# A change to a kernel

A Trainium2 kernel in raw Bass. Each change is traced through the code before it is run; then its result is given, and at the end why.

## The inputs

From the reference program:

~~~python
kernel_name = 'mk_conv_preact_d4_conv_nchw8_r4_adc212'
~~~

The reference program's inputs, by name, type and shape:

~~~text
x: float32 [2, 8, 256, 256]
L0_conv_w1: float32 [8, 256, 1024]
L0_conv_b1: float32 [8, 1024]
L0_conv_w2: float32 [8, 1024, 256]
L0_conv_b2: float32 [8, 256]
L1_conv_weight: float32 [8, 8, 3, 3]
L1_conv_bias: float32 [8]
L2_conv_w1: float32 [8, 256, 1024]
L2_conv_b1: float32 [8, 1024]
L2_conv_w2: float32 [8, 1024, 256]
L2_conv_b2: float32 [8, 256]
L3_conv_w1: float32 [8, 256, 1024]
L3_conv_b1: float32 [8, 1024]
L3_conv_w2: float32 [8, 1024, 256]
L3_conv_b2: float32 [8, 256]
~~~

## The kernel

This version passes the check below. Parts that the changes do not touch are left out, as marked.

~~~python
from contextlib import ExitStack
import concourse.bass as bass
import concourse.mybir as mybir
F32 = mybir.dt.float32
F32R = mybir.dt.float32r
ALU = mybir.AluOpType
ACT = mybir.ActivationFunctionType
AX = mybir.AxisListType
B, C, N, D, H = 2, 8, 256, 256, 1024
PART = 128
DC = D // PART
NC = N // PART
TOK = B * N
HT = H // PART
NPAIR = C // 2
LAYERS = 3
EXPERTS = LAYERS * C
BCOLS = C * HT + C * DC
GN_EPS = 1e-5
RING = 4
GROUPS = 2
SPAN = PART // GROUPS
SQUARE = 32
NSQ = PART // SQUARE
KS = 3
ROWS = PART // C
OUTR = ROWS - (KS - 1)
NBLK = -(-D // OUTR)
DP = OUTR * (NBLK - 1) + ROWS
NP = N + 2
TILES = -(-NBLK // 2)
CRING, HRING = 4, 3
BEHIND = 4
BANKS = 3
BOTH = tuple(range(B))
HALVED = (C - 1, C)
PASSES = [(E, bs) for E in range(EXPERTS) for bs in (((0,), (1,)) if E in HALVED else (BOTH,))]
UNITS = HT * len(PASSES)
FINAL = len(PASSES) - 1
def pass_of(E, b):
    return next(p for p, (e, bs) in enumerate(PASSES) if e == E and b in bs)
def first_pass(E):
    return pass_of(E, 0)
def last_pass(E):
    return pass_of(E, B - 1)
def unit(p, t):
    return HT * p + t
def halved(p):
    return len(PASSES[p][1]) == 1
def width(p):
    return N * len(PASSES[p][1])
SPLITS = [(p, b) for p, (E, bs) in enumerate(PASSES) for b in bs]
def split_no(p, b):
    return SPLITS.index((p, b))
def evicted_by(p):
    return DC * (p + 1)
PA, PB, PC, PD = (pass_of(E, b) for E in HALVED for b in range(B))
def split_steps():
    at = {}
    for p, b in SPLITS[2:]:
        if p == PD:
            at[unit(PC, 6)] = (p, b)
        elif p != PC:
            at[unit(p - 1, (4 if p == 2 else 2) + 2 * b)] = (p, b)
    return at
AHEAD = 2
def chunk(E, k):
    return (0, 1, 4, 2, 3, 5, 6, 7)[k] if E == 0 else k
def split_by(E, k):
    return 8 * E + [chunk(E, i) for i in range(8)].index(k) + 1
def weight_steps():
    at = {0: [(0, 2)], 1: [(0, 3), (0, 4)], 2: [(0, 5), (0, 6)], 3: [(0, 7)]}
    for E in range(1, EXPERTS):
        p = first_pass(E) - 1
        steps = [unit(p, t) for t in range(HT)]
        if E == 1:
            steps = [3, 4, 4, 5, 5, 6, 7, 7]
        elif E == C:
            steps = [unit(q, t) for q in (PA, PB) for t in (1, 3, 5, 7)]
        elif E == C + 1:
            steps = [unit(PC, 7)] + [unit(PD, t) for t in range(1, 8)]
        for k, u in enumerate(steps):
            at.setdefault(u, []).append((E, k))
    return at
SPLIT_AT = split_steps()
WEIGHTS_AT = weight_steps()
TURNS = (9, 11, 13, 15, 25, 27, 29, 31)
READ_BACK = {5: (0,), 6: (1, 2), 7: (3,), 8: (4, 5)}
LAST = dict(evict=0, sums=1, aggregate=1, mean=3, eps=5, scale=6)
FIRST = dict(sums=13, aggregate=13, mean=14, eps=15, scale=16, split=17, round=18)
def usual(p, sums):
    return dict(sums=sums, aggregate=unit(p, 1), mean=unit(p, 3), variance=unit(p, 5), eps=unit(p, 6), scale=unit(p, 7))
JOBS = [
    ((0,), BOTH, -1, {}),
    ((2,), BOTH, -1, dict(aggregate=7, mean=8, variance=10, eps=10, scale=11)),
    ((4,), BOTH, -1, usual(2, {4: unit(2, 0)})),
    ((6,), BOTH, -1, usual(4, {6: unit(4, 0)})),
    ((0, 2, 4), BOTH, 0, usual(PA, {0: unit(3, 0), 2: unit(5, 0), 4: unit(PA, 0)})),
    ((6,), (0,), 0, dict(early=unit(PA, 6), sums={6: unit(PB, 2)}, aggregate=unit(PB, 2), mean=unit(PB, 3),
                         variance=unit(PB, 4), eps=unit(PB, 4), scale=unit(PB, 5))),
    ((6,), (1,), 0, dict(early=unit(PB, 6))),
    ((0,), (0,), 0.5, {}),
    ((0,), (1,), 0.5, dict(sums={0: unit(PC, 2)}, aggregate=unit(PC, 2), mean=unit(PC, 4), variance=unit(PC, 5),
                           eps=unit(PC, 5), scale=unit(PC, 5))),
    ((2,), BOTH, 0.5, usual(PD, {2: unit(PD, 0)})),
    ((4, 6), BOTH, 0.5, usual(pass_of(10, 0), {6: unit(pass_of(9, 0), 4), 4: unit(pass_of(10, 0), 0)})),
    ((0, 2, 4), BOTH, 1, dict(sums={0: unit(pass_of(11, 0), 0), 2: unit(pass_of(13, 0), 0),
                                    4: unit(pass_of(14, 0), 3)},
                              aggregate=unit(pass_of(14, 0), 4), mean=unit(pass_of(14, 0), 5),
                              variance=unit(pass_of(14, 0), 6), eps=unit(pass_of(14, 0), 7),
                              scale=unit(pass_of(15, 0), 0))),
    ((6,), BOTH, 1, usual(pass_of(20, 0), {6: unit(pass_of(20, 0), 0)})),
]
SECOND_SUMS = 3
SECOND_TURN = 3
PAIRS = 3
NJOBS = len(JOBS)
LAST_CONV_JOB = {b: max(J for J, (_, bs, of, _) in enumerate(JOBS) if of == 0 and b in bs) for b in range(B)}
LAST_JOB = LAST_CONV_JOB[B - 1]
FIRST_JOB = LAST_JOB + 1
def jobs_at(stage, u):
    return [J for J, job in enumerate(JOBS) if job[3].get(stage) == u]
def made_by(E):
    return (-1, 0.5, 1)[E // C]
def place(of):
    return (-1, 0, 0.5, 1).index(of)
def job_of(E, b):
    e = E % C
    return next(J for J, job in enumerate(JOBS) if job[2] == made_by(E) and e - e % 2 in job[0] and b in job[1])
def weighed(J):
    return sum(len(job[0]) * len(job[1]) for job in JOBS[:J])
def rows_back(k):
    d, end = OUTR * k, min(OUTR * (k + 1), D)
    j = 1
    parts = []
    while d < end:
        n = min(end, (d // SPAN + 1) * SPAN) - d
        parts.append((j, n, d // PART, d % PART // SPAN, d % SPAN))
        d, j = d + n, j + n
    return parts
PIECES_BACK = sum(len(rows_back(k)) for k in range(NBLK))
def blocks(q):
    b, i = divmod(q, TILES)
    first = 4 * (i // 2) + i % 2
    return b, slice(first, min(first + 3, NBLK), 2)
def blocks_in(q):
    own = blocks(q)[1]
    return range(own.start, own.stop, own.step)
def tile_width(q):
    return len(blocks_in(q))
assert sorted(k for q in range(TILES) for k in blocks_in(q)) == list(range(NBLK))
def build(nc, x, w1, b1, w2, b2, cw, cb, out):
    x1_dram = nc.dram_tensor("x1_scratch", (C, DP, TOK), F32, kind="Internal").ap()
    with ExitStack() as ctx:
        def sb(name, shape, dt=F32, where=ctx):
            return where.enter_context(nc.sbuf_tensor(name, shape, dt))
        def bank(name):
            return ctx.enter_context(nc.psum_tensor(name, [PART, 512], F32))
        def sem(name):
            return ctx.enter_context(nc.semaphore(name))
# ... lines 161 to 163 left out
        XT = sb("XT", [PART, DC, C, B, N])
        W1raw = sb("W1raw", [PART, DC, H])
        W2raw = sb("W2raw", [PART, HT, D])
# ... lines 167 to 170 left out
        XN = sb("XN", [PART, DC, B, N])
        Xh = sb("Xh", [PART, 2, DC, B, N], F32R)
        Xl = sb("Xl", [PART, 2, DC, B, N], F32R)
        ident = sb("ident", [PART, PART])
# ... lines 175 to 177 left out
        bias1_rows = sb("bias1_rows", [C * HT, LAYERS, PART])
# ... lines 179 to 182 left out
        BN = sb("BN", [PART, NPAIR, B, 2, 6])
        MV = sb("MV", [PART, PAIRS, B, 2])
        DM = sb("DM", [PART, PAIRS, B])
        SQ = sb("SQ", [PART, PAIRS, B])
        Q = sb("Q", [PART, PAIRS, B])
        VE = sb("VE", [PART, PAIRS, B])
        NEG = sb("NEG", [PART, LAYERS + 1, NPAIR, 2, B])
        RS = sb("RS", [PART, LAYERS + 1, NPAIR, B])
        CST = sb("CST", [PART, B])
        shift = sb("shift", [PART, NPAIR])
        shifted = sb("shifted", [PART, C, NPAIR])
        CB = sb("CB", [PART, C, B])
# ... lines 195 to 216 left out
        BAND = sb("BAND", [PART, KS, ROWS, C], F32R)
        sb("spare_mid", [PART, 320])
        with ExitStack() as use:
            NAT = sb("NAT", [PART, NPAIR, B, 2, NC, D], F32, use)
        with ExitStack() as use:
            XFIN = sb("XFIN", [PART, 2, DC, B, N], F32, use)
            OUTT = sb("OUTT", [PART, B, NC * D], F32, use)
        XC = sb("XC", [PART, B, NBLK, NP])
        HR = sb("HR", [PART, 2, TOK])
# ... lines 226 to 228 left out
        ACC = [[bank(f"ACC_{i}_{m}") for m in range(DC)] for i in range(2)]
        STAT = bank("STAT")
        TR = bank("TR")
        ROT = [ACC[1][0], ACC[1][1], ACC[0][0], ACC[0][1]]
        x_first = [sem(f"x_first{i}") for i in range(2 * B)]
# ... lines 234 to 237 left out
        w1_in, w2_in, bias_in, conv_in = sem("w1_in"), sem("w2_in"), sem("bias_in"), sem("conv_in")
# ... lines 239 to 241 left out
        bias_moved, bias_tr, bias1_t, bias2_t = sem("bias_moved"), sem("bias_tr"), sem("bias1_t"), sem("bias2_t")
        bn_done, mv_done, mean_mm, dm_done = sem("bn_done"), sem("mv_done"), sem("mean_mm"), sem("dm_done")
# ... lines 244 to 246 left out
        whi, wlo = sem("whi"), sem("wlo")
# ... lines 248 to 259 left out
        x2_in = [sem(f"x2_in{b}") for b in range(B)]
# ... lines 261 to 264 left out
        def wait(eng, s, value):
            if value > 0:
                eng.wait_ge(s, value)
        def of_job(J, t):
            es, bs, _, _ = JOBS[J]
            return t[:, 0:len(es), bs[0]:bs[-1] + 1]
        def stat(J, i):
            return of_job(J, STAT[:, PAIRS * B * i:PAIRS * B * (i + 1)].rearrange("p (k b) -> p k b", b=B))
        def kept(J, t):
            es, bs, of, _ = JOBS[J]
            return t[:, place(of), es[0] // 2:es[0] // 2 + len(es)]
        def acc(p, m):
            return ACC[p % 2][m][:, 0:width(p)]
        def conv_bank(q):
            return (ACC[PC % 2] + [TR])[q % BANKS]
        def w1_loaded(E):
            return 16 * min(E, C - 1) + 16 * GROUPS * max(E + 1 - C, 0)
        def w2_columns(w, E):
            return w.rearrange("p t (c g i) -> p (t c) g i", c=DC, g=GROUPS)
        def w2_stored(w, E):
            if E < C or E == EXPERTS - 1:
                return w2_columns(w, E)
            return w.rearrange("p t (c i g) -> p (t c) g i", c=DC, g=GROUPS)
        def bank_of(i):
            return ROT[i % 4 if i < 6 else i % 2]
        def evacuated(i):
            return (in_evac_dve, i // 2 - 2) if i % 2 == 0 else (in_evac_act, i // 2 + 3)
        def stored(e):
            return 16 * NSQ * e
        def same_slot(p):
            E, bs = PASSES[p]
            return [pass_of(E - 2, b) for b in bs] if E >= 2 else []
        @block.sync
        def _(sp):
            def load_second(e):
                for b in range(B):
                    sp.dma_start(NAT[:, 1, b, e], x[b, 2 + e].rearrange("(c p) d -> p c d", p=PART)
                                 ).then_inc(x_second[e], 16)
            def load_squares(g, e):
                for b in range(B):
                    for k in range(NSQ):
                        own = x[b, 2 * g + e, 0, SQUARE * k:SQUARE * (k + 1)]
                        runs = bass.AP(tensor=own.tensor, offset=own.offset,
                                       ap=[[N // SQUARE * D, SQUARE], [PART, N // SQUARE * DC], [1, SQUARE]])
                        sp.dma_start(NAT[SQUARE * k:SQUARE * (k + 1), g, b, e].rearrange("p c d -> p (c d)")
                                     .rearrange("p (a r) -> p a r", r=SQUARE), runs).then_inc(x_in[g], 16)
            def load_biases():
                for f in range(LAYERS):
                    sp.dma_start(bias1_rows[:, f, :], b1[f].rearrange("e (t p) -> (e t) p", p=PART)).then_inc(bias_in, 16)
                    sp.dma_start(bias2_rows[C * DC * f:C * DC * (f + 1)], b2[f].rearrange("e (c p) -> (e c) p", p=PART)
                                 ).then_inc(bias_in, 16)
            def load_w1(E):
                f, e = divmod(E, C)
                wait(sp, wlo, split_by(E - 1, 3) if E else 0)
                if f == 0:
                    sp.dma_start(W1raw[:], w1[f][e].rearrange("(c p) h -> p c h", p=PART)).then_inc(w1_in, 16)
                    return
                for g in range(GROUPS):
                    sp.dma_start(W1raw[g:PART:GROUPS], w1[f][e].rearrange("(c g i) h -> g i c h", g=GROUPS, i=SPAN)[g]
                                 ).then_inc(w1_in, 16)
            def load_w2(E):
                f, e = divmod(E, C)
                wait(sp, wlo, 8 * E)
                sp.dma_start(W2raw[:], w2[f][e].rearrange("(t p) d -> p t d", p=PART)).then_inc(w2_in, 16)
            for e in range(2):
                sp.dma_start(NAT[:, 0, 0, e], x[0, e].rearrange("(c p) d -> p c d", p=PART)).then_inc(x_first[B * e], 16)
            for hh in range(2):
                sp.dma_start(W1raw[:, :, 512 * hh:512 * hh + 512],
                             w1[0][0][:, 512 * hh:512 * hh + 512].rearrange("(c p) h -> p c h", p=PART)
                             ).then_inc(w1_first[hh], 16)
                if hh == 0:
                    load_biases()
                    for i in range(2 * B):
                        sp.wait_ge(x_first[i], 16)
                    load_second(0)
                sp.dma_start(W2raw[:, HT // 2 * hh:HT // 2 * (hh + 1)],
                             w2[0][0][H // 2 * hh:H // 2 * (hh + 1)].rearrange("(t p) d -> p t d", p=PART)
                             ).then_inc(w2_first[hh], 16)
            load_second(1)
            load_w1(1)
            load_w2(1)
            load_squares(2, 0)
            load_w1(2)
            load_squares(2, 1)
            load_w2(2)
            def load_conv():
                for i in range(C):
                    sp.dma_start(conv_rep[i:PART:C], cw[:, i].rearrange("o a b -> o (a b)").unsqueeze(0)
                                 .broadcast_to([ROWS, C, KS * KS])).then_inc(conv_in, 16)
                sp.dma_start(conv_out[:], cw.rearrange("o i a b -> o (i a b)").unsqueeze(0)
                             .broadcast_to([ROWS, C, C * KS * KS])).then_inc(conv_in, 16)
                sp.dma_start(conv_bias[:], cb.unsqueeze(0).broadcast_to([PART, C])).then_inc(conv_in, 16)
            def store_x1(e, bs, done):
                sp.wait_ge(evicted, evicted_by(pass_of(e, bs[-1])))
                cols = slice(bs[0] * N, (bs[-1] + 1) * N)
                rows = x1_dram[e, :, cols].rearrange("r (b n) -> r b n", n=N)
                for i, b in enumerate(bs):
                    sp.dma_start(rows[1:D + 1, i].rearrange("(c p) n -> p c n", p=PART), XT[:, :, e, b]
                                 ).then_inc(done, 16)
                    sp.dma_start(rows[D + 1:DP, i], XT[PART - 1:PART, DC - 1, e, b].unsqueeze(1)
                                 .broadcast_to([1, DP - D - 1, N])).then_inc(done, 16)
                sp.dma_start(rows[0:1], XT[0:1, 0, e, bs[0]:bs[-1] + 1]).then_inc(done, 16)
            def load_xc(e, bs, stored, value, done):
                if e == 0:
                    sp.wait_ge(in_turned, B * C // 2)
                sp.wait_ge(stored, value)
                for b in bs:
                    first = x1_dram[e, 0:ROWS, b * N:(b + 1) * N]
                    windows = bass.AP(tensor=first.tensor, offset=first.offset,
                                      ap=[[TOK, ROWS], [OUTR * TOK, NBLK], [1, N]])
                    sp.dma_start(XC[e:PART:C, b, :, 1:N + 1], windows).then_inc(done, 16)
            def give_back(q):
                b, own = blocks(q)
                sp.wait_ge(cadded, q + 1)
                for j, n, c, g, i in rows_back(own.start):
                    sp.dma_start(XT[GROUPS * i + g:GROUPS * (i + n):GROUPS, c, :, b],
                                 XC[j * C:(j + n) * C, b, own.start, 1:N + 1]).then_inc(x2_in[b], 16)
            for E in range(3, C + 1):
                store_x1(E - 3, BOTH, x1_out)
# ... lines 384 to 436 left out
        def _(pool):
            nc.gpsimd.memset(ident[:], 0.0).then_inc(diag_zero, 1)
            nc.gpsimd.memset(ones_mean[:], 1.0 / PART).then_inc(consts, 1)
            nc.gpsimd.memset(half[:], -0.5).then_inc(consts, 1)
# ... lines 441 to 453 left out
            def rstd(J):
                es, bs, of, _ = JOBS[J]
                pool.wait_ge(ve_done, J + 1)
                nc.gpsimd.tensor_tensor(kept(J, RS)[:, :, bs[0]:bs[-1] + 1], of_job(J, VE), of_job(J, half), ALU.pow
                                        ).then_inc(rs_done, 1)
            def double_edges(b):
                pool.wait_ge(xc_in, 16 * B * (C - 1))
                pool.wait_ge(xc_last[b], 16)
                nc.gpsimd.tensor_copy(XC[:, b, :, 0:1], XC[:, b, :, 1:2]).then_inc(pads, 1)
                nc.gpsimd.tensor_copy(XC[:, b, :, NP - 1:NP], XC[:, b, :, N:N + 1]).then_inc(pads, 1)
                pool.wait_ge(pads, 2 + 2 * b)
            for J in range(NJOBS):
                rstd(J)
                if J == 0:
                    pool.wait_ge(bias_in, 16 * 2 * LAYERS)
                    nc.gpsimd.tensor_copy(bias2_apart[:].rearrange("r (i g) -> r g i", g=GROUPS),
                                          bias2_rows[:].rearrange("r (g i) -> r g i", g=GROUPS)).then_inc(bias_moved, 1)
# ... lines 471 to 474 left out
        def _(act):
            def x_evac(i):
                e, b = divmod(i, B)
                act.wait_ge(in_tr, i + 1)
                src = bank_of(i)
                nc.scalar.activation(XT[:, :, e, b], src[:].rearrange("p (c n) -> p c n", c=DC), ACT.Copy
                                     ).then_inc(in_evac_act, 1)
            def w_hi(E, k):
                par, free = E % 2, HT * (last_pass(E - 2) + 1) if E >= 2 else 0
                k = chunk(E, k)
                if k < 4:
                    hh, c = divmod(k, DC)
                    if E == 0:
                        act.wait_ge(w1_first[hh], 16)
                    else:
                        act.wait_ge(w1_in, w1_loaded(E))
                    wait(act, g1_done, free)
                    at = slice(hh * 512, hh * 512 + 512)
                    dst, src = W1h[:, par, c, at], W1raw[:, c, at]
                else:
                    if E == 0:
                        act.wait_ge(w2_first[(k - 4) // 2], 16)
                    else:
                        act.wait_ge(w2_in, 16 * E)
                    wait(act, g2_done, free)
                    at = slice(2 * (k - 4), 2 * (k - 4) + 2)
                    dst, src = w2_stored(W2h[:, par, at], E), w2_columns(W2raw[:, at], E)
                nc.scalar.activation(dst, src, ACT.Copy).then_inc(whi, 1)
            def x_hi(p, b):
                E = PASSES[p][0]
                par = E % 2
                act.wait_ge(xn_done, split_no(p, b) + 1)
                if E >= 2:
                    act.wait_ge(g1_done, HT * (pass_of(E - 2, b) + 1))
                nc.scalar.activation(Xh[:, par, :, b], XN[:, :, b], ACT.Copy).then_inc(xhi, 1)
            def gelu(u):
# ... lines 511 to 514 left out
                wait(act, hlo, u - 1)
                act_of_layer = ACT.Gelu if f == LAYERS - 1 else ACT.Gelu_apprx_tanh
                col = HT * e + t
                nc.scalar.activation(HR[:, u % 2, 0:n], G1[u % 2][:, 0:n], act_of_layer,
# ... lines 519 to 523 left out
            def conv_high(q):
                b, own = blocks(q)
                w = tile_width(q)
                if q == 0:
                    act.wait_ge(prep, 5 + KS + KS * (KS + 2))
                if q % TILES == 0:
                    act.wait_ge(pads, 2 + 2 * b)
                    act.wait_ge(cst_done, 2 + 2 * b)
                wait(act, conv_mm, q - HRING + 1)
                nc.scalar.activation(Ch[:, q % HRING, 0:w], XC[:, b, own], ACT.Copy, scale=CST[:, b:b + 1]
                                     ).then_inc(chi, 1)
            def give_back(q):
                b, own = blocks(q)
                if tile_width(q) < 2:
                    return
                act.wait_ge(cadded, q + 1)
                for j, n, c, g, i in rows_back(blocks_in(q)[-1]):
                    nc.scalar.dma_start(XT[GROUPS * i + g:GROUPS * (i + n):GROUPS, c, :, b],
                                        XC[j * C:(j + n) * C, b, blocks_in(q)[-1], 1:N + 1]).then_inc(x2_in[b], 16)
            for e in range(2):
                nc.scalar.dma_start(NAT[:, 0, 1, e], x[1, e].rearrange("(c p) d -> p c d", p=PART)
                                    ).then_inc(x_first[B * e + 1], 16)
            act.wait_ge(consts, 2)
            nc.scalar.activation(gelu_table[:], half[:, 0], ACT.Gelu_apprx_tanh)
            for i in range(4):
                x_evac(i)
            for k in range(2):
                w_hi(0, k)
            x_hi(0, 0)
            act.wait_ge(bias_tr, LAYERS)
            nc.scalar.activation(BT1[:], TR[:, 0:LAYERS * C * HT].rearrange("p (f c) -> p f c", f=LAYERS), ACT.Copy
                                 ).then_inc(bias1_t, 1)
            x_evac(4)
            act.wait_ge(bias1_t, 1)
            for u in range(UNITS):
                p, t = divmod(u, HT)
                E = PASSES[p][0]
                if u == unit(PC, 0):
                    for q in range(B * TILES):
                        conv_high(q)
                        if q >= BEHIND:
                            give_back(q - BEHIND)
                        if q == FIRST["round"]:
                            x_hi(PC, 0)
                    for q in range(B * TILES - BEHIND, B * TILES):
                        give_back(q)
                gelu(u)
                for weight in WEIGHTS_AT.get(u, ()):
                    w_hi(*weight)
                if u in SPLIT_AT:
                    x_hi(*SPLIT_AT[u])
                if u == SECOND_TURN:
                    x_evac(6)
            act.wait_ge(final_done, 1)
            act.wait_ge(out_st[0], stored(C - 1))
            nc.scalar.activation(OUTT[:, 0], ACC[FINAL % 2][0][:], ACT.Copy
                                 ).then_inc(out_evac, 1)
        @block.vector
        def _(dve):
            def x_evac(i):
                e, b = divmod(i, B)
                dve.wait_ge(in_tr, i + 1)
                nc.vector.tensor_copy(XT[:, :, e, b], bank_of(i)[:].rearrange("p (c n) -> p c n", c=DC)
                                      ).then_inc(in_evac_dve, 1)
            def turn_in(g, i):
                e, b = divmod(i, B)
                if i == 0:
                    dve.wait_ge(x_in[g], 16 * 2 * B * NSQ)
                src = NAT[:, g, b, e].rearrange("p c d -> p (c d)").rearrange("p (s c r) -> p c s r", c=DC, r=SQUARE)
                for c in range(DC):
                    ins = nc.vector.transpose(XT[:, c, 2 * g + e, b].rearrange("p (i s) -> p s i", i=SQUARE), src[:, c])
                ins.then_inc(in_turned, 1)
            summed, fixed = [0], [0]
            def sums_of_rows(g, i):
                e, b = divmod(i, B)
                dve.wait_ge(*((x_first[i], 16) if g == 0 else (x_second[e], 16 * B)))
                nc.vector.bn_stats(BN[:, g, b, e], NAT[:, g, b, e].rearrange("p c d -> p (c d)")).then_inc(bn_done, 1)
                summed[0] += 1
            def sums(J, e, channels=(0, 1)):
                _, bs, of, _ = JOBS[J]
                for b in bs:
                    for i in channels:
                        if of == -1:
                            dve.wait_ge(in_turned, 2 * e - 4)
                        if of == 0:
                            dve.wait_ge(evicted, evicted_by(pass_of(e + i, b)))
                        elif of == 0.5:
                            dve.wait_ge(x2_in[b], 16 * PIECES_BACK)
                        elif of == 1:
                            dve.wait_ge(evicted, evicted_by(pass_of(C + e + i, b)))
                        nc.vector.bn_stats(BN[:, e // 2, b, i], XT[:, :, e + i, b]).then_inc(bn_done, 1)
                        summed[0] += 1
                if of == 0.5:
                    dve.wait_ge(bn_done, summed[0])
                    for b in bs:
                        dve.wait_ge(cb_done, b + 1)
                        for i in channels:
                            at = BN[:, e // 2, b, i, 1:5:3]
                            nc.vector.tensor_scalar(at, at, CB[:, e + i, b:b + 1], None, ALU.add).then_inc(mean_fixed, 1)
                            fixed[0] += 1
            def aggregate(J):
                es, bs, of, _ = JOBS[J]
                dve.wait_ge(bn_done, summed[0])
                wait(dve, mean_fixed, fixed[0])
                for k, e in enumerate(es):
                    for b in bs:
                        nc.vector.bn_aggr(MV[:, k, b], BN[:, e // 2, b].rearrange("p i s -> p (i s)")).then_inc(mv_done, 1)
            def deviate(J):
                es, bs, of, _ = JOBS[J]
                mv = of_job(J, MV)
                dve.wait_ge(mean_mm, J + 1)
                nc.vector.tensor_tensor(of_job(J, DM), mv[:, :, :, 0], stat(J, 0), ALU.subtract).then_inc(dm_done, 1)
                neg = kept(J, NEG)[:, :, :, bs[0]:bs[-1] + 1]
                if of != 0.5:
                    nc.vector.tensor_scalar(neg[:, :, 0], stat(J, 0), -1.0, None, ALU.mult).then_inc(neg_done, 1)
                else:
                    bias = CB[:, es[0]:es[-1] + 2, bs[0]:bs[-1] + 1].rearrange("p (k i) b -> p k i b", i=2)
                    nc.vector.tensor_tensor(neg, bias, stat(J, 0).unsqueeze(2).broadcast_to([PART, len(es), 2, len(bs)]),
# ... lines 642 to 646 left out
            def add_eps(J):
                dve.wait_ge(var_mm, J + 1)
                wait(dve, rs_done, J)
                nc.vector.tensor_scalar(of_job(J, VE), stat(J, 1), GN_EPS, None, ALU.add).then_inc(ve_done, 1)
# ... lines 651 to 663 left out
            def norm(p, b):
                E = PASSES[p][0]
                J = job_of(E, b)
                l, g = place(made_by(E)), E % C // 2
                i = E % 2 if made_by(E) == 0.5 else 0
                dve.wait_ge(neg_done, J + 1)
                dve.wait_ge(rs_done, J + 1)
                nc.vector.tensor_scalar(XN[:, :, b], XT[:, :, E % C, b], NEG[:, l, g, i, b:b + 1],
                                        RS[:, l, g, b:b + 1], ALU.add, ALU.mult).then_inc(xn_done, 1)
            def round_at_once(p, b):
                E = PASSES[p][0]
                J = job_of(E, b)
                l, g = place(made_by(E)), E % C // 2
                dve.wait_ge(neg_done, J + 1)
                dve.wait_ge(rs_done, J + 1)
                nc.vector.tensor_scalar(Xh[:, E % 2, :, b], XT[:, :, E % C, b], NEG[:, l, g, 0, b:b + 1],
                                        RS[:, l, g, b:b + 1], ALU.add, ALU.mult).then_inc(xhi, 1)
            def x_lo(p, b):
                par = PASSES[p][0] % 2
                if p == 0:
                    dve.wait_ge(xn_done, b + 1)
                dve.wait_ge(xhi, split_no(p, b if p else B - 1) + 1)
                nc.vector.tensor_tensor(Xl[:, par, :, b], XN[:, :, b],
                                        Xh[:, par, :, b].bitcast(F32), ALU.subtract).then_inc(xlo, 1)
            def h_lo(u):
                n = width(u // HT)
                dve.wait_ge(hhi, u + 1)
                nc.vector.tensor_tensor(Hl[:, u % RING, 0:n], HR[:, u % 2, 0:n],
                                        Hh[:, u % RING, 0:n].bitcast(F32), ALU.subtract).then_inc(hlo, 1)
# ... lines 693 to 710 left out
            def turn_out(E, b):
                n = E - 2 * C
                dve.wait_ge(evicted, evicted_by(len(PASSES) - EXPERTS + E))
                wait(dve, out_st[b], stored(n))
                for c in range(DC):
                    dst = OUTT[:, b].rearrange("p (s c g o) -> p c s o g", c=DC, g=GROUPS, o=SQUARE // GROUPS)[:, c]
                    ins = nc.vector.transpose(dst, XFIN[:, E % 2, c, b].rearrange("p (i s) -> p s i", i=SQUARE))
                ins.then_inc(out_evac, 1)
            def add_final_bias():
                e = C - 1
                for m in range(DC):
                    at = XT[:, m, e]
                    nc.vector.tensor_scalar(at, at, BT2[:, LAYERS - 1, e, m:m + 1], None, ALU.add).then_inc(final_in, 1)
            def to_partitions(b):
                dve.wait_ge(neg_done, LAST_CONV_JOB[b] + 1)
                dve.wait_ge(rs_done, LAST_CONV_JOB[b] + 1)
                nc.vector.tensor_tensor(of_group[:], RS[:, place(0), :, b], group[:], ALU.mult).then_inc(cst_done, 1)
                dve.wait_ge(cst_done, 2 * b + 1)
                nc.vector.tensor_reduce(CST[:, b:b + 1], of_group[:], AX.X, ALU.add).then_inc(cst_done, 1)
# ... lines 730 to 776 left out
            def signs_everywhere():
                dve.wait_ge(signs_mm, 1)
                nc.vector.tensor_scalar(signs[:], STAT[:, 64:64 + C * NPAIR].rearrange("p (o g) -> p o g", o=C),
                                        float(C), None, ALU.mult).then_inc(signs_done, 1)
# ... lines 781 to 793 left out
            def conv_low(q):
                b, own = blocks(q)
                w = tile_width(q)
                dve.wait_ge(chi, q + 1)
                wait(dve, conv_mm, q - CRING + 1)
                nc.vector.scalar_tensor_tensor(Cl[:, q % CRING, 0:w], XC[:, b, own], CST[:, b:b + 1],
                                               Ch[:, q % HRING, 0:w].bitcast(F32), ALU.mult, ALU.subtract
                                               ).then_inc(clo, 1)
            def conv_add(q):
                b, own = blocks(q)
                w = tile_width(q)
                dve.wait_ge(conv_mm, q + 1)
                at = XC[:, b, own, 1:N + 1]
                nc.vector.scalar_tensor_tensor(at, conv_bank(q)[:, 0:w * N].rearrange("p (k n) -> p k n", k=w),
                                               conv_mean[:, 0:1], at, ALU.mult, ALU.add).then_inc(cadded, 1)
            def beside_tile(q):
# ... lines 810 to 821 left out
                if q == FIRST["sums"]:
                    sums(FIRST_JOB, 0)
                if q == FIRST["aggregate"]:
                    aggregate(FIRST_JOB)
                if q == FIRST["mean"]:
                    deviate(FIRST_JOB)
                if q == FIRST["eps"]:
                    add_eps(FIRST_JOB)
                if q == FIRST["scale"]:
                    norm(PC, 0)
                if q == FIRST["split"]:
                    x_lo(PC, 0)
            for i in range(2 * B):
                sums_of_rows(0, i)
            aggregate(0)
            deviate(0)
            add_eps(0)
# ... lines 839 to 844 left out
            for b in range(B):
                x_lo(0, b)
            x_evac(5)
            def take_biases():
                dve.wait_ge(bias_tr, LAYERS + 2)
                n = C * DC
                for f in range(LAYERS):
                    at = LAYERS * C * HT + (f if f == 0 else LAYERS + f) * n
                    nc.vector.tensor_copy(BT2[:, f], TR[:, at:at + n].rearrange("p (e m) -> p e m", e=C)
                                          ).then_inc(bias2_t, 1)
                dve.wait_ge(bias2_t, LAYERS)
            for u in range(UNITS):
                p, t = divmod(u, HT)
                E = PASSES[p][0]
                for J in jobs_at("aggregate", u):
                    if u not in JOBS[J][3].get("sums", {}).values():
                        aggregate(J)
                if u == unit(PC, 0):
                    conv_low(0)
                    for q in range(B * TILES):
                        if q + 1 < B * TILES:
                            conv_low(q + 1)
                        conv_add(q)
                        beside_tile(q)
                if t == 2 and p > 0 and p != PC:
                    evict(p - 1)
                for J in jobs_at("aggregate", u):
                    if "early" in JOBS[J][3]:
                        sums(J, JOBS[J][0][0], (1,))
                        aggregate(J)
                h_lo(u)
                for weight in WEIGHTS_AT.get(u, ()):
                    w_lo(*weight)
                for J in range(NJOBS):
                    es, bs, of, steps = JOBS[J]
                    if steps.get("early") == u:
                        sums(J, es[0], (0,))
                    if "early" not in steps:
                        for e in es:
                            if steps.get("sums", {}).get(e) == u:
                                sums(J, e)
                                if steps["aggregate"] == u:
                                    aggregate(J)
                    if steps.get("mean") == u:
                        deviate(J)
                    if steps.get("eps") == u:
                        add_eps(J)
                    if steps.get("scale") == u:
                        for b in range(B):
                            if J == LAST_CONV_JOB[b]:
                                to_partitions(b)
                if u + 1 in SPLIT_AT:
                    if SPLIT_AT[u + 1][0] == 2:
                        dve.wait_ge(*evacuated(7))
                        dve.wait_ge(*evacuated(8))
                    norm(*SPLIT_AT[u + 1])
                if u in SPLIT_AT:
                    x_lo(*SPLIT_AT[u])
                if u == SECOND_TURN:
                    x_evac(7)
                    take_biases()
                if SECOND_SUMS <= u < SECOND_SUMS + 2 * B:
                    sums_of_rows(1, u - SECOND_SUMS)
                for b in range(B):
                    if u == (unit(PB, 6), unit(PC, 1))[b]:
                        biases_of(b)
                if u == unit(FINAL - 1, 6):
                    add_final_bias()
                if E > 2 * C and t in (3, 5):
                    turn_out(E - 1, (t - 3) // 2)
                if u in TURNS:
                    turn_in(*divmod(TURNS.index(u) + 4 * B, 2 * B))
                if E == 5 and t == 6:
                    signs_and_means()
                if E == 6 and t in (5, 7):
                    (signs_of_pairs if t == 5 else signs_everywhere)()
                if E == 6 and t in (2, 4, 6):
                    band(t // 2 - 1)
            dve.wait_ge(final_done, B)
            dve.wait_ge(out_st[B - 1], stored(C - 1))
            nc.vector.tensor_copy(OUTT[:, B - 1], ACC[FINAL % 2][B - 1][:]
                                  ).then_inc(final_dve, 1)
        @block.tensor
        def _(pe):
            def x_transpose(i):
                e, b = divmod(i, B)
                if i < 2 * B:
                    pe.wait_ge(x_first[i], 16)
                else:
                    pe.wait_ge(x_second[e - 2], 16 * B)
                if i in (4, 5):
                    pe.wait_ge(in_evac_act, i - 3)
                elif i > 5:
                    pe.wait_ge(*evacuated(i - 1))
                dst = bank_of(i)
                for c in range(DC):
                    for r in range(NC):
                        at = c * N + r * PART
                        ins = nc.tensor.transpose(dst[:, at:at + PART],
                                                  NAT[:, e // 2, b, e % 2, r, c * PART:(c + 1) * PART], ident[:])
                ins.then_inc(in_tr, 1)
            def stay_busy(n):
                for _ in range(n):
                    nc.tensor.matmul(G1[1][:, 0:PART], ident[:], ones_mean[:], start=True, stop=True)
            def mean_over_partitions(J):
                pe.wait_ge(mv_done, weighed(J + 1))
                wait(pe, ve_done, J)
                nc.tensor.matmul(stat(J, 0), ones_mean[:], of_job(J, MV)[:, :, :, 0], start=True, stop=True
                                 ).then_inc(mean_mm, 1)
            def variance_over_partitions(J):
                pe.wait_ge(q_done, J + 1)
                pe.wait_ge(neg_done, J + 1)
                nc.tensor.matmul(stat(J, 1), ones_mean[:], of_job(J, Q), start=True, stop=True).then_inc(var_mm, 1)
            def g1(u):
                p, t = divmod(u, HT)
                E, bs = PASSES[p]
                par, n = E % 2, width(p)
# ... lines 962 to 965 left out
                    parts = [(w, Xh, c) for c in range(DC) for w in (W1l, W1h)] + [(W1h, Xl, c) for c in range(DC)]
                    pe.wait_ge(xhi, split_no(p, bs[-1]) + 1)
                    pe.wait_ge(wlo, split_by(E, 1))
                if t == HT // 2:
                    pe.wait_ge(wlo, split_by(E, 3))
                for i, (w, xx, c) in enumerate(parts):
                    if t == 0 and i == 2 * DC:
                        pe.wait_ge(xlo, split_no(p, bs[-1]) + 1)
                    rhs = xx[:, par, c, bs[0]:bs[-1] + 1].rearrange("p b n -> p (b n)")
                    ins = nc.tensor.matmul(G1[u % 2][:, 0:n], w[:, par, c, col], rhs,
                                           start=i == 0, stop=i == len(parts) - 1)
                ins.then_inc(g1_done, 1)
            def first_steps():
                pe.wait_ge(whi, 2)
                pe.wait_ge(xhi, B)
                for i, (w, xx) in enumerate(((W1h, Xh), (W1l, Xh), (W1h, Xl))):
                    if i == 1:
                        pe.wait_ge(wlo, split_by(0, 1))
                    elif i == 2:
                        pe.wait_ge(xlo, B)
                    for u in range(2):
                        for c in range(DC):
                            ins = nc.tensor.matmul(G1[u][:], w[:, 0, c, u * PART:(u + 1) * PART],
                                                   xx[:, 0, c].rearrange("p b n -> p (b n)"),
                                                   start=i == 0 and c == 0, stop=i == 2 and c == DC - 1)
                        if i == 2:
                            ins.then_inc(g1_done, 1)
            def g2(u):
                p, t = divmod(u, HT)
                E, par, n = PASSES[p][0], PASSES[p][0] % 2, width(p)
                pe.wait_ge(hhi, u + 1)
                if t % 2 == 0:
                    pe.wait_ge(wlo, split_by(E, 4 + t // 2))
                if t == 0:
                    wait(pe, evicted, evicted_by(p - 2))
                    if p == 0:
                        pe.wait_ge(in_evac_act, 2 * B)
                    if p == 1:
                        for i in (7, 8):
                            pe.wait_ge(*evacuated(i))
                    if p == PC:
                        pe.wait_ge(cadded, B * TILES)
                high, low = Hh[:, u % RING, 0:n], Hl[:, u % RING, 0:n]
                for m in range(DC):
                    col = slice(m * PART, (m + 1) * PART)
                    nc.tensor.matmul(acc(p, m), W2l[:, par, t, col], high, start=t == 0, stop=False)
                    nc.tensor.matmul(acc(p, m), W2h[:, par, t, col], high, start=False, stop=False)
                pe.wait_ge(hlo, u + 1)
                for m in range(DC):
                    col = slice(m * PART, (m + 1) * PART)
                    ins = nc.tensor.matmul(acc(p, m), W2h[:, par, t, col], low, start=False, stop=t == HT - 1)
                ins.then_inc(g2_done, 1)
            def final_residual(b):
                if b == 0:
                    pe.wait_ge(final_in, DC)
                    pe.wait_ge(evicted, evicted_by(FINAL - 2))
                for r in range(NC):
                    for c in range(DC):
                        at = r * D + c * PART
                        nc.tensor.matmul(ACC[FINAL % 2][b][:, at:at + PART].rearrange("p (g i) -> p i g", g=GROUPS),
                                         XT[:, c, C - 1, b, r * PART:(r + 1) * PART], ident[:],
                                         start=r == 0 and c == 0, stop=False, is_transpose=True)
            def final_g2(u):
                t = u % HT
# ... lines 1030 to 1034 left out
                for b in range(B):
                    for r in range(NC):
                        own = slice(b * N + r * PART, b * N + (r + 1) * PART)
                        for i, (high, w) in enumerate(((Hh, W2l), (Hh, W2h), (Hl, W2h))):
                            ins = nc.tensor.matmul(ACC[FINAL % 2][b][:, r * D:(r + 1) * D], high[:, u % RING, own],
                                                   w[:, par, t], start=False,
                                                   stop=t == HT - 1 and r == NC - 1 and i == 2)
                    if t == HT - 1:
                        ins.then_inc(final_done, 1)
                if t < HT - 1:
                    ins.then_inc(g2_done, 1)
            def conv_tile(q):
# ... lines 1047 to 1052 left out
                parts = [(xx, ring, kh) for xx, ring in ((Ch, HRING), (Cl, CRING)) for kh in range(KS)]
                for i, (xx, ring, kh) in enumerate(parts):
                    if i == KS:
                        pe.wait_ge(clo, q + 1)
                    ins = nc.tensor.matmul(conv_bank(q)[:, 0:w * N].rearrange("p (k n) -> p k n", k=w),
                                           BAND[:, kh].rearrange("p j o -> p (j o)"),
                                           xx[:, q % ring, 0:w, kh:kh + N], start=i == 0, stop=i == len(parts) - 1)
                ins.then_inc(conv_mm, 1)
            pe.wait_ge(consts, 3)
            stay_busy(5)
            for i in range(4):
                x_transpose(i)
            stay_busy(5)
            mean_over_partitions(0)
            stay_busy(3)
            variance_over_partitions(0)
            pe.wait_ge(bias_in, 16 * 2 * LAYERS)
            for f in range(LAYERS):
                nc.tensor.transpose(TR[:, f * C * HT:(f + 1) * C * HT], bias1_rows[:, f, :],
                                    ident[0:C * HT, 0:C * HT]).then_inc(bias_tr, 1)
            for i in (4, 5):
                x_transpose(i)
            stay_busy(2)
            first_steps()
            def turn_biases():
                n = LAYERS * C * DC
                pe.wait_ge(bias1_t, 1)
                pe.wait_ge(bias_moved, 1)
                for i, rows in enumerate((bias2_rows, bias2_apart)):
                    at = LAYERS * C * HT + i * n
                    nc.tensor.transpose(TR[:, at:at + n], rows[:], ident[0:n, 0:n]).then_inc(bias_tr, 1)
            for u in range(UNITS):
                p, t = divmod(u, HT)
                E = PASSES[p][0]
                if u == unit(PC, 0):
                    g2(u - 2)
                    conv_tile(0)
                    g2(u - 1)
                    for q in range(1, B * TILES):
                        conv_tile(q)
                        if q == LAST["mean"]:
                            mean_over_partitions(LAST_JOB)
                        if q == LAST["mean"] + 1:
                            variance_over_partitions(LAST_JOB)
                        if q == FIRST["mean"]:
                            pe.wait_ge(gelu_done, unit(PC, 0))
                            stay_busy(6)
                            mean_over_partitions(FIRST_JOB)
                        if q == FIRST["mean"] + 1:
                            variance_over_partitions(FIRST_JOB)
                if u >= 2:
                    g1(u)
                if p == FINAL and t >= 2:
                    final_g2(u - 2)
                elif u >= 2 and not (p == PC and t < 2):
                    g2(u - 2)
                if p == FINAL and t < B:
                    final_residual(t)
                if u == SECOND_TURN:
                    for i in (6, 7):
                        x_transpose(i)
                    turn_biases()
                for J in jobs_at("mean", u):
                    mean_over_partitions(J)
                for J in jobs_at("variance", u):
                    variance_over_partitions(J)
                if u == unit(6, 6):
                    pe.wait_ge(signs_done, 5)
                    nc.tensor.matmul(STAT[:, 64:64 + C * NPAIR], ones_mean[:],
                                     own_apart[:].rearrange("p o g -> p (o g)"), start=True, stop=True
                                     ).then_inc(signs_mm, 1)
                if u == unit(PA, 0):
                    pe.wait_ge(signs_done, 6)
            for u in (UNITS - 2, UNITS - 1):
                final_g2(u)
_INS = {"x": (B, C, N, D)}
# ... lines 1129 to 1132 left out
def kernel(**inputs):
# ... lines 1134 to 1138 left out
    for name, shape in _INS.items():
        arrays[f"in_{name}"] = np.ascontiguousarray(inputs[name])
        t[name] = nc.dram_tensor(f"in_{name}", shape, F32, kind="ExternalInput").ap()
    out = nc.dram_tensor("out_x", (B, C, N, D), F32, kind="ExternalOutput").ap()
# ... lines 1143 to 1148 left out
~~~

## The check

Each version is built for the chip and then run in the instruction-level simulator with its race detector on. The run must end, and the outputs must be finite and agree with the reference within bounds. A version can fail by a data race, a semaphore race, a deadlock, NaN or inf, wrong values, a read of memory that it has not written, or a refusal by the build. The simulator fills memory that was never written with NaN and refuses most reads of bytes that still belong to an earlier tile. The race detector takes semaphore waits and drains, with what follows from them, as order. Queue order serves between TensorE's matmuls and transposes, except in the row-tile case below; on another engine it does not order a compute instruction's write after an earlier compute instruction's read, whatever the distance. It also counts as data races, when nothing orders them, two engines on one PSUM bank and 32-partition quadrant, reads included; two matmuls from different row tiles of one tiling mode into one bank and quadrant; and two Pool instructions in which different Q7 cores both read or both write the same 16 partitions, the cores being counted from each operand's start partition. A wait on an engine's compute instruction covers its earlier compute instructions. Most reads of SBUF or PSUM bytes last written under another tensor's name are refused, padding included.

## Change 1, to the kernel above

~~~diff
--- before.py
+++ after.py
@@ -61,7 +61,8 @@
         if p == PD:
             at[unit(PC, 6)] = (p, b)
         elif p != PC:
-            at[unit(p - 1, (4 if p == 2 else 2) + 2 * b)] = (p, b)
+            first, apart = {2: (4, 2), PD + 2: (5, 1)}.get(p, (2, 2))
+            at[unit(p - 1, first + apart * b)] = (p, b)
     return at
 AHEAD = 2
 def chunk(E, k):
@@ -78,7 +79,7 @@
         elif E == C:
             steps = [unit(q, t) for q in (PA, PB) for t in (1, 3, 5, 7)]
         elif E == C + 1:
-            steps = [unit(PC, 7)] + [unit(PD, t) for t in range(1, 8)]
+            steps = [unit(PC, 7)] + [unit(PD, t) for t in (0, 1, 3, 5, 6)] + [unit(PD + 1, t) for t in (0, 1)]
         for k, u in enumerate(steps):
             at.setdefault(u, []).append((E, k))
     return at
@@ -102,8 +103,9 @@
     ((0,), (0,), 0.5, {}),
     ((0,), (1,), 0.5, dict(sums={0: unit(PC, 2)}, aggregate=unit(PC, 2), mean=unit(PC, 4), variance=unit(PC, 5),
                            eps=unit(PC, 5), scale=unit(PC, 5))),
-    ((2,), BOTH, 0.5, usual(PD, {2: unit(PD, 0)})),
-    ((4, 6), BOTH, 0.5, usual(pass_of(10, 0), {6: unit(pass_of(9, 0), 4), 4: unit(pass_of(10, 0), 0)})),
+    ((2,), BOTH, 0.5, dict(aggregate=unit(PD + 1, 0), mean=unit(PD + 1, 1), variance=unit(PD + 1, 3),
+                           eps=unit(PD + 1, 3), scale=unit(PD + 1, 4))),
+    ((4, 6), BOTH, 0.5, usual(pass_of(10, 0), {6: unit(pass_of(9, 0), 6), 4: unit(pass_of(10, 0), 0)})),
     ((0, 2, 4), BOTH, 1, dict(sums={0: unit(pass_of(11, 0), 0), 2: unit(pass_of(13, 0), 0),
                                     4: unit(pass_of(14, 0), 3)},
                               aggregate=unit(pass_of(14, 0), 4), mean=unit(pass_of(14, 0), 5),
@@ -111,8 +113,9 @@
                               scale=unit(pass_of(15, 0), 0))),
     ((6,), BOTH, 1, usual(pass_of(20, 0), {6: unit(pass_of(20, 0), 0)})),
 ]
+SPREAD_JOB = 9
 SECOND_SUMS = 3
-SECOND_TURN = 3
+SECOND_TURN = (1, 2)
 PAIRS = 3
 NJOBS = len(JOBS)
 LAST_CONV_JOB = {b: max(J for J, (_, bs, of, _) in enumerate(JOBS) if of == 0 and b in bs) for b in range(B)}
@@ -333,14 +336,13 @@
                              w1[0][0][:, 512 * hh:512 * hh + 512].rearrange("(c p) h -> p c h", p=PART)
                              ).then_inc(w1_first[hh], 16)
                 if hh == 0:
+                    load_second(0)
                     load_biases()
-                    for i in range(2 * B):
-                        sp.wait_ge(x_first[i], 16)
-                    load_second(0)
+                else:
+                    load_second(1)
                 sp.dma_start(W2raw[:, HT // 2 * hh:HT // 2 * (hh + 1)],
                              w2[0][0][H // 2 * hh:H // 2 * (hh + 1)].rearrange("(t p) d -> p t d", p=PART)
                              ).then_inc(w2_first[hh], 16)
-            load_second(1)
             load_w1(1)
             load_w2(1)
             load_squares(2, 0)
@@ -550,10 +552,10 @@
             for k in range(2):
                 w_hi(0, k)
             x_hi(0, 0)
+            x_evac(4)
             act.wait_ge(bias_tr, LAYERS)
             nc.scalar.activation(BT1[:], TR[:, 0:LAYERS * C * HT].rearrange("p (f c) -> p f c", f=LAYERS), ACT.Copy
                                  ).then_inc(bias1_t, 1)
-            x_evac(4)
             act.wait_ge(bias1_t, 1)
             for u in range(UNITS):
                 p, t = divmod(u, HT)
@@ -572,7 +574,7 @@
                     w_hi(*weight)
                 if u in SPLIT_AT:
                     x_hi(*SPLIT_AT[u])
-                if u == SECOND_TURN:
+                if u == SECOND_TURN[0]:
                     x_evac(6)
             act.wait_ge(final_done, 1)
             act.wait_ge(out_st[0], stored(C - 1))
@@ -613,6 +615,16 @@
                             dve.wait_ge(evicted, evicted_by(pass_of(C + e + i, b)))
                         nc.vector.bn_stats(BN[:, e // 2, b, i], XT[:, :, e + i, b]).then_inc(bn_done, 1)
                         summed[0] += 1
+                if of == 0.5:
+                    fix_means(J, e, channels)
+            def sum_behind_conv(J, i):
+                e, b = divmod(i, B)
+                dve.wait_ge(x2_in[b], 16 * PIECES_BACK)
+                at = JOBS[J][0][0]
+                nc.vector.bn_stats(BN[:, at // 2, b, e], XT[:, :, at + e, b]).then_inc(bn_done, 1)
+                summed[0] += 1
+            def fix_means(J, e, channels):
+                _, bs, of, _ = JOBS[J]
                 if of == 0.5:
                     dve.wait_ge(bn_done, summed[0])
                     for b in bs:
@@ -857,6 +869,8 @@
                 p, t = divmod(u, HT)
                 E = PASSES[p][0]
                 for J in jobs_at("aggregate", u):
+                    if J == SPREAD_JOB:
+                        fix_means(J, JOBS[J][0][0], (0, 1))
                     if u not in JOBS[J][3].get("sums", {}).values():
                         aggregate(J)
                 if u == unit(PC, 0):
@@ -893,6 +907,8 @@
                         for b in range(B):
                             if J == LAST_CONV_JOB[b]:
                                 to_partitions(b)
+                if p == PD and t >= HT - 2 * B:
+                    sum_behind_conv(SPREAD_JOB, t - HT + 2 * B)
                 if u + 1 in SPLIT_AT:
                     if SPLIT_AT[u + 1][0] == 2:
                         dve.wait_ge(*evacuated(7))
@@ -900,7 +916,7 @@
                     norm(*SPLIT_AT[u + 1])
                 if u in SPLIT_AT:
                     x_lo(*SPLIT_AT[u])
-                if u == SECOND_TURN:
+                if u == SECOND_TURN[1]:
                     x_evac(7)
                     take_biases()
                 if SECOND_SUMS <= u < SECOND_SUMS + 2 * B:
@@ -975,11 +991,17 @@
                     ins = nc.tensor.matmul(G1[u % 2][:, 0:n], w[:, par, c, col], rhs,
                                            start=i == 0, stop=i == len(parts) - 1)
                 ins.then_inc(g1_done, 1)
+            def turn_first_biases():
+                pe.wait_ge(bias_in, 16 * 2 * LAYERS)
+                for f in range(LAYERS):
+                    nc.tensor.transpose(TR[:, f * C * HT:(f + 1) * C * HT], bias1_rows[:, f, :],
+                                        ident[0:C * HT, 0:C * HT]).then_inc(bias_tr, 1)
             def first_steps():
                 pe.wait_ge(whi, 2)
                 pe.wait_ge(xhi, B)
                 for i, (w, xx) in enumerate(((W1h, Xh), (W1l, Xh), (W1h, Xl))):
                     if i == 1:
+                        turn_first_biases()
                         pe.wait_ge(wlo, split_by(0, 1))
                     elif i == 2:
                         pe.wait_ge(xlo, B)
@@ -1062,14 +1084,11 @@
             stay_busy(5)
             for i in range(4):
                 x_transpose(i)
-            stay_busy(5)
+            stay_busy(1)
             mean_over_partitions(0)
             stay_busy(3)
             variance_over_partitions(0)
-            pe.wait_ge(bias_in, 16 * 2 * LAYERS)
-            for f in range(LAYERS):
-                nc.tensor.transpose(TR[:, f * C * HT:(f + 1) * C * HT], bias1_rows[:, f, :],
-                                    ident[0:C * HT, 0:C * HT]).then_inc(bias_tr, 1)
+            stay_busy(2)
             for i in (4, 5):
                 x_transpose(i)
             stay_busy(2)
@@ -1108,9 +1127,9 @@
                     g2(u - 2)
                 if p == FINAL and t < B:
                     final_residual(t)
-                if u == SECOND_TURN:
-                    for i in (6, 7):
-                        x_transpose(i)
+                if u in SECOND_TURN:
+                    x_transpose(6 + SECOND_TURN.index(u))
+                if u == SECOND_TURN[1]:
                     turn_biases()
                 for J in jobs_at("mean", u):
                     mean_over_partitions(J)
~~~

### Trace

1. The diff, hunk by hunk.
   - `split_steps`: pass PD+2 splits at t=5 and 6 of the pass before. Touches XN, Xh, Xl.
   - `weight_steps`: expert 9 gets new units. Touches W1raw, W2raw, W1h/W2h, `whi`, `wlo`.
   - JOBS: job 9 is spread; job 10's channel-6 sums move to t=6.
   - `SPREAD_JOB`; `SECOND_TURN` becomes (1, 2).
   - SP: `load_second` is earlier, without the `x_first` waits. Touches NAT slot 1.
   - ACT: `x_evac(4)` before BT1; `x_evac(6)` at u=1.
   - DVE: `fix_means`, `sum_behind_conv` (BN, `bn_done`, `x2_in`); `x_evac(7)` and `take_biases` at u=2.
   - PE: first bias transposes move inside `first_steps` (TR); fewer `stay_busy`; transposes 6 and 7 at u=1 and 2.

2. Numbers. Passes 0..6 are E 0..6, PA=7, PB=8 (E=7), PC=9, PD=10 (E=8), pass 11 is E=9, pass 12 is E=10, FINAL=25. Units: unit(10,0)=80, unit(11,0)=88, unit(12,0)=96.

3. Splits. `PD + 2` = 12, so (12,0) is at unit(11,5)=93 and (12,1) at 94. `norm(12,0)` runs on DVE at u=92. `job_of(10,b)`: e=2, made by 0.5, gives job 9. Its eps is at unit(11,3)=91, before `norm`, which waits `rs_done` 10 and `neg_done` 10. Pool's `rstd(9)` needs `ve_done` 10 only. `g1(96)` waits `xhi` and `xlo`. This closes.

4. Job 9. At t=4..7 of pass 10, i=0..3 gives (e,b)=(0,0),(0,1),(1,0),(1,1); each waits `x2_in[b]` at its full count and writes BN[:,1,b,e] from XT channel 2+e. At u=88 `fix_means` waits `bn_done` at `summed[0]`, then aggregate waits `mean_fixed`. PE mean at u=89, deviate at 89, variance at 91, eps at 91. Evictions of passes 9 to 11 go by expert to channels 0 and 1, as far as printed lines show (evict is left out), so channels 2 and 3 stay put. Job 10's sums at unit(11,6)=94 come after job 9's aggregate, so no count mixes. Closed.

5. Start-up. Does early `load_second(0)` overwrite anything? It writes NAT slot 1, which nothing used before; slot 0 holds the first channels. Readers wait `x_second`. Closed.
   Does the bias transpose inside `first_steps` disturb the open groups? It writes TR; the groups are in G1[0] and G1[1], other banks. A start flag clears only its own bank, as the Trainium skill's PSUM page states for `first_mm`.
   Is there a cycle? ACT's `x_evac(4)` needs `in_tr` 5, issued before `first_steps`; `whi` 2 and ACT's `x_hi(0,0)` precede it in ACT's queue. PE then waits `bias_in`, from SP with no wait in front. No cycle.

6. Second turn. `x_transpose(6)` at u=1 into ROT[0]=ACC[1][0] waits `evacuated(5)` = (`in_evac_act`, 5), which is `x_evac(4)`. `x_transpose(7)` at u=2 into ACC[1][1] waits `in_evac_dve` 1, which is `x_evac(5)`. At u=2 PE runs g1(2) and g2(0) first; g2(0) writes ACC[0] after `in_evac_act` 4. Its `wlo` 3 comes from DVE at u=0. DVE's `x_evac(7)` at u=2 follows h_lo(2), fed by g1(2). `turn_biases` is PE u=2, ahead of `take_biases`' need. Pass 1 waits both later evacuations. Closed.

7. Weights of expert 9. `steps = [unit(PC, 7)] + ... (0, 1, 3, 5, 6) ... + [unit(PD + 1, t) for t in (0, 1)]` is 79, 80, 81, 83, 85, 86, 88, 89: eight entries. Expert 10 takes `p = first_pass(10) - 1` = 11, steps 88..95. The table is filled with E ascending, so WEIGHTS_AT[88] = [(9,6),(10,0)] and WEIGHTS_AT[89] = [(9,7),(10,1)].
   Question: do the count-based waits survive this order? Through expert 8 there are 72 splits; (9,0)..(9,5) bring `wlo` to 78. Then (9,6) makes 79, (10,0) makes 80, (9,7) makes 81, (10,1) makes 82. But `split_by(9,7)` = 80 and `split_by(10,0)` = 81. The two are exchanged.

8. Who relies on 80? `load_w2(E)` does `wait(sp, wlo, 8 * E)`: for E=10 that is 80. It then writes all of `W2raw[:]` by DMA. The 80th increment is the split of (10,0), a W1 chunk. Chunk (9,7) still has to read `W2raw[:, 6:8]`, at u=89, on ACT in `w_hi(9,7)` and on DVE in `w_lo(9,7)`.
   Does another wait hold the DMA back? `w_hi(9,7)` waits `w2_in` 144, already met by expert 9's load. `load_w1(10)` waits `split_by(9,3)` = 76, met at u=83. SP lines after `store_x1(E - 3, ...)` are left out; no printed line ties the load to the 81st split.
   Body of `w_lo` is left out. If it waits `whi` by `split_by(10,0)` = 81, then w_lo(10,0) starts only after ACT's w_hi(9,7), and ACT's read is covered by chance. DVE's own w_lo(9,7), which forms the low part and comes after w_lo(10,0), has its increment as number 81, which SP does not wait for. Its read of raw chunk 7 remains unordered with the DMA write. If the `whi` wait is looser, ACT's read is exposed as well.

9. Could that chance wait of 81 deadlock? DVE in u=88 would wait for ACT in u=89. gelu(89) waits `hlo` 88, meaning h_lo(87), and g1(89) on PE, with g2(86) before it, needing `hlo` 87. DVE has done h_lo(88). ACT proceeds, so no cycle shows.
   Other users of the counts: g2 at t=6 of pass 11 waits 80, but g2(93) already waited `hlo` 94, and h_lo(93) follows w_lo(9,7) on DVE. g1(96) waits `split_by(10,1)` = 82, which is really (10,1). These survive.

10. Weighing. The start-up and job changes close by printed waits. The exchange of (9,7) and (10,0) lets SP refill W2raw while chunk 7 of expert 9 is still to be read; a late read could also give wrong weights, but the unordered DMA write against the engine read is met first. Forecast: a data race on W2raw between `load_w2(10)` and the split of (9,7). The remaining doubt is an unseen wait in SP's left-out loop.

Verdict before the run: it fails with a data race (chance of passing: 5 in 100).

### Result

The version failed with a data race.

~~~text
RaceCondition: Single-core race (core 0)
WRITE(W2raw) without proper synchronization with prior op READ(W2raw) which is DVE instruction #449, but this WRITE is only synchronized with DVE instructions through #447. The current op is SDMA packets on HWDGE queue of SP (qSPDynamicHW) engines 0,1,2,3,4,5,6,7,8,9,10,11,12,13,14,15 (#163 on engine 0).
Prior Instruction I-3419 : DVE TensorTensor wait:S[whi]>=80 out=[dt.float32r@W2l_set+3584:[[4096, 128], [128, 4], [1, 2], [2, 64]]] in=[dt.float32@W2raw_set+1536:[[2048, 128], [1, 512]], dt.float32@W2h_set+3584:[[4096, 128], [128, 4], [1, 2], [2, 64]]] op=AluOpType.subtract  update:S[wlo]++1
Current Instruction I-274 :  SP DMACopy wait:S[wlo]>=80 out=[dt.float32@W2raw_set:[[2048, 128], [256, 8], [1, 256]]] in=[dt.float32@in_L2_conv_w2_set+524288:[[256, 128], [32768, 8], [1, 256]]] queue=qSPDynamicHW mode=Copy oob_is_err=True cce_op=AluOpType.bypass single_packet=False ant_dge_precooked=True  update:S[w2_in]+=16
~~~

## Trying a fix

Step 8 found this fault: current SP DMACopy waits wlo>=80, and prior DVE #449 reads W2raw+1536, chunk (9,7), under whi>=80 but supplies increment 81. Expert 9 must finish before (10,0); pairing its last chunks at unit 88 restores every count without delaying expert 10.

~~~diff
--- before.py
+++ after.py
@@ -80,5 +80,5 @@
             steps = [unit(q, t) for q in (PA, PB) for t in (1, 3, 5, 7)]
         elif E == C + 1:
-            steps = [unit(PC, 7)] + [unit(PD, t) for t in (0, 1, 3, 5, 6)] + [unit(PD + 1, t) for t in (0, 1)]
+            steps = [unit(PC, 7)] + [unit(PD, t) for t in (0, 1, 3, 5, 6)] + [unit(PD + 1, 0)] * 2
         for k, u in enumerate(steps):
             at.setdefault(u, []).append((E, k))
~~~

Unit 88 now runs (9,6), (9,7), (10,0), so increments 79, 80 and 81 match split_by, and load_w2(10) follows both reads of expert 9's last chunk. The list still has eight entries. ACT's (9,7) needs only expert 9's load and old g2 work, so no new cycle appears. Spreading job 9 and the earlier start-up remain; their printed waits close, while left-out SP and eviction lines keep some risk of a hidden second fault. Chance of passing: 88 in 100.

The patched version passed the check.

The pass, in the simulator and not on a chip, confirms that the race is gone and that no second fault stood behind it. The patch cures the fault: the 80th increment is again the last split of expert 9, and no wait is added. It gives up the spread of that expert's last two chunks over units 88 and 89. Moving (10,0) to unit 89, behind (9,7), would also restore the counts. No hunk was tested alone.

## Why change 1 failed

A count names the chunk that its formula means only while the splits come expert by expert, in the order that `split_by` assumes; that rule comes from the code, where `split_by` and `8 * E` are computed from position and not from the schedule. Before the change `range(1, 8)` ended expert 9 at unit 87, one unit before expert 10 began, so the order held. A chip can be harmed (not run): the Trainium skill's architecture overview describes the engines as independent and ordered only by semaphores, so late reads could take expert 10's weights.

The trace in hindsight. The forecast was right. Steps 7 and 8 decided it, and they hold. Step 8 rested on the left-out body of `w_lo`; the message prints `wait:S[whi]>=80` on the (9,7) subtract, which fits a wait by `split_by`, so (10,0) likely waits 81 and covers ACT's read as step 8 supposed. Step 10's doubt about an unseen SP wait is settled by the checker, which found no order that covers the read. Step 4 rested on the left-out `evict`; the patched version keeps that part of the change and passed.

To carry over. When work counted on one semaphore is rescheduled, list the increments in issue order and check that each waited value still belongs to the piece of work that its formula names. Where it does not, another order must cover that work, as `hlo` does for `g2` in step 9.
